# A change to a kernel

A Trainium2 kernel in raw Bass. Each change is traced through the code before it is run; then its result is given, and at the end why.

## The inputs

From the reference program:

~~~python
kernel_name = 'mk_xattn_ffn_d2_seqx_r8_d050d2'
~~~

The reference program's inputs, by name, type and shape:

~~~text
x: float32 [16, 128, 128]
ctx_1024: float32 [16, 128, 128]
fside_BxSx4_0: float32 [16, 128, 4]
L0_xattn_Wq: float32 [1024, 128]
L0_xattn_bq: float32 [1024]
L0_xattn_Wk: float32 [1024, 128]
L0_xattn_bk: float32 [1024]
L0_xattn_Wv: float32 [1024, 128]
L0_xattn_bv: float32 [1024]
L0_xattn_Wo: float32 [128, 1024]
L0_xattn_bo: float32 [128]
L0_xattn_Wg: float32 [16, 8]
L0_xattn_bg: float32 [16]
L0_ffn_w1: float32 [512, 128]
L0_ffn_b1: float32 [512]
L0_ffn_w2: float32 [128, 512]
L0_ffn_b2: float32 [128]
L1_xattn_igate_kernel: float32 [384, 8]
L1_xattn_igate_bias: float32 [8]
L1_xattn_fgate_kernel: float32 [384, 8]
L1_xattn_fgate_bias: float32 [8]
L1_ffn_router_w: float32 [128, 16]
L1_ffn_gate_w: float32 [16, 128, 64]
L1_ffn_up_w: float32 [16, 128, 64]
L1_ffn_down_w: float32 [16, 64, 128]
L1_ffn_shared_gate_w: float32 [128, 128]
L1_ffn_shared_up_w: float32 [128, 128]
L1_ffn_shared_down_w: float32 [128, 128]
~~~

## The kernel

This version passes the check below. Parts that the changes do not touch are left out, as marked.

~~~python
from contextlib import ExitStack
import math
import concourse.bass as bass
from concourse import mybir
F32 = mybir.dt.float32
BF16 = mybir.dt.bfloat16
F16 = mybir.dt.float16
ALU = mybir.AluOpType
ACT = mybir.ActivationFunctionType
AX = mybir.AxisListType
P = 128
B = 16
# ... lines 13 to 16 left out
HG = 4
# ... lines 18 to 28 left out
E1 = 16
FX = 64
EC = E1 * FX // P
# ... lines 32 to 42 left out
NSPLIT = 3
def after(eng, sem, value):
    if isinstance(value, int) and value <= 0:
        return
    eng.wait_ge(sem, value)
# ... lines 48 to 53 left out
    def add(self, ins):
        self.n += 1
        ins.then_inc(self.sem, 1)
    def sync(self):
        self.eng.wait_ge(self.sem, self.n)
    def then(self, ins):
        self.add(ins)
        self.sync()
# ... lines 62 to 72 left out
def build(nc, T, out, stage):
    ctx = ExitStack()
    with ctx:
        def sb(name, shape, dt=F32, where=ctx):
            return where.enter_context(nc.sbuf_tensor(name, shape, dt))
# ... lines 78 to 81 left out
        identb = sb("identb", [P, P], BF16)
# ... lines 83 to 85 left out
        steps = dict(dve=Order(ctx.enter_context(nc.semaphore("dve_order"))),
                     pool=Order(ctx.enter_context(nc.semaphore("pool_order"))),
                     asked=ctx.enter_context(nc.semaphore("sqrt_asked")),
                     shift=sb("ln_shift", [P, B]),
                     shift_ready=ctx.enter_context(nc.semaphore("ln_shift_ready")),
                     dve_xn=ctx.enter_context(nc.semaphore("dve_xn")),
                     act_xn=ctx.enter_context(nc.semaphore("act_xn")),
                     given=ctx.enter_context(nc.semaphore("sqrt_given")),
                     spent=[])
        later = dict(
# ... lines 96 to 104 left out
            rw=sb("rw", [P, E1]),
            moe_w2=sb("moe_w2", [P, 3, 2, NC, P], F16),
            rw2=sb("rw2", [P, 2, E1], F16),
            rowmax=sb("rowmax", [P, B, 1]),
            gk=sb("gk", [P, 3, 2, H1]),
            gb=sb("gb", [P, 2, H1]),
            gate_in=ctx.enter_context(nc.semaphore("gate_in")),
            ffn_in=ctx.enter_context(nc.semaphore("ffn_in")),
            moe_in=ctx.enter_context(nc.semaphore("moe_in")),
# ... lines 114 to 119 stand in the diff
        with for_attention:
            attention_phases(nc, T, sb, for_attention, x_sb, ctx_sb, ctxT2, ident, identb, bnst, mv, rstd,
                             later, steps)
        for name, shape, dt in (("order_i", [P, E1], mybir.dt.int32), ("desc", [P, E1], F32),
                                ("coefT", [P, B, P], BF16), ("spread", [P, EC, 2, FX], BF16)):
            later[name] = sb(name, shape, dt)
        with ExitStack() as for_mlstm:
            ahead = dict(
# ... lines 128 to 131 left out
                kS_in=for_mlstm.enter_context(nc.semaphore("ml_kS_in")),
                rows_set=for_mlstm.enter_context(nc.semaphore("ml_rows_set")),
            )
            if stage >= 2:
                with ExitStack() as scope:
                    ffn_phase(nc, T, sb, scope, x_sb, ctx_sb, ctxT2, ident, identb, bnst, mv, rstd, steps, later,
                              ahead)
            if stage >= 3:
                with ExitStack() as scope:
                    mlstm_phase(nc, T, sb, scope, x_sb, ctx_sb, ctxT2, ident, identb, bnst, mv, rstd, steps, later,
                                ahead)
        if stage >= 4:
            with ExitStack() as scope:
                moe_phase(nc, sb, scope, x_sb, ident, identb, bnst, mv, rstd, steps, later, out)
        else:
            s_out = ctx.enter_context(nc.semaphore("s_out"))
# ... lines 148 to 152 left out
def attention_phases(nc, T, sb, scope, x_sb, ctx_sb, ctxT2, ident, identb, bnst, mv, rstd, later, steps):
# ... lines 154 to 173 left out
    with ExitStack() as prep:
        prepare_phase(nc, T, sb, prep, x_sb, ctx_sb, ctxT2, ident, identb, bnst, mv, rstd, steps, **buf)
    with ExitStack() as loop:
        attention_loop(nc, T, sb, loop, x_sb, ctxT2, identb, ident, bnst, mv, later, steps, **buf)
def prepare_phase(nc, T, sb, scope, x_sb, ctx_sb, ctxT2, ident, identb, bnst, mv, rstd, steps,
# ... lines 179 to 255 left out
    def flat(a):
        return a.rearrange("p g m -> p (g m)")
# ... lines 258 to 263 left out
    def columns_of_places():
        return place[:, :, 0:2].unsqueeze(3).to_broadcast([P, B, 2, GN])
    def spun_bank(c):
        return psB[:, c % 4].rearrange("p (j h) m -> p j (h m)", j=2)
    with nc.Block() as block:
# ... lines 269 to 277 left out
        def _(act):
# ... lines 279 to 283 left out
            nc.scalar.copy(half_of_kinds(0), columns_of_places()).then_inc(kinds_ready, 1)
            def beta_out(t):
                act.wait_ge(beta_psum, t + 1)
                nc.scalar.copy(beta[:, 4 * t:4 * t + 4], psB[:, t]).then_inc(beta_ready, 1)
# ... lines 288 to 306 left out
            def spun_high(c):
# ... lines 308 to 310 left out
                nc.scalar.copy(spun_hi[:, c % 4], psB[:, c % 4].rearrange("p a m -> p (a m)")
# ... lines 312 to 337 left out
            nc.scalar.copy(spin_hi[:], angle[:]).then_inc(spin_hi_ready, 1)
            nc.scalar.preload_act_table(ACT.Exp)
            act.wait_ge(wave_ready, 1)
            nc.scalar.copy(emb2[:, 0, 0], wave[:, 0]).then_inc(emb_hi, 1)
# ... lines 342 to 348 left out
        def _(pool):
# ... lines 350 to 352 left out
            order.add(g.memset(identb[:], 0.0))
# ... lines 354 to 356 left out
            g.affine_select(out=identb[:], in_=identb[:], compare_op=ALU.not_equal, fill=1.0,
# ... lines 358 to 363 left out
            pool.dma_start(bo_in[:], T["L0_xattn_bo"].rearrange("(o n) -> o n", o=1)
                           .to_broadcast([P, P])).then_inc(bias_in, 16)
# ... lines 366 to 371 left out
            order.then(g.tensor_tensor(kron[:], wgp[:].unsqueeze(2).to_broadcast([P, H0, GN]),
                                       delta32[:].unsqueeze(1).to_broadcast([P, H0, GN]), ALU.mult))
            order.then(g.tensor_copy(kron2[:, 0], kron[:]))
            order.add(g.tensor_tensor(kron2[:, 1], kron[:], kron2[:, 0], ALU.subtract))
            pool.wait_ge(lnshift_ready, 1)
            for t in range(4):
                b = 4 * t + 2
                g.tensor_scalar(xn[:, b], x_sb[:, b], mv[:, b, 0:1], rstd[:, b:b + 1],
                                ALU.subtract, ALU.mult).then_inc(xn_pool, 1)
            pool.wait_ge(mix2_ready, 1)
            g.tensor_tensor(mixer[:], mix2[:].unsqueeze(2).to_broadcast([P, H0, HALF, TERMS]),
                            batch8[:].unsqueeze(1).unsqueeze(3).to_broadcast([P, H0, HALF, TERMS]),
                            ALU.mult).then_inc(mixer_ready, 1)
            pool.wait_ge(emb_hi, 1)
            order.add(g.tensor_tensor(emb2[:, 0, 1], wave[:, 0], emb2[:, 0, 0], ALU.subtract))
            pool.wait_ge(spin2_ready, 1)
            order.add(g.tensor_tensor(spin[:].rearrange("p (j q) m -> p j q m", j=2),
                                      spin2[:].rearrange("p (j m) -> p j m", j=2).unsqueeze(2)
                                      .to_broadcast([P, 2, HALF, P]),
                                      batch8[:].unsqueeze(1).unsqueeze(3).to_broadcast([P, 2, HALF, P]), ALU.mult))
        @block.vector
        def _(dve):
# ... lines 394 to 399 left out
            v.tensor_copy(repeat[:].rearrange("p g (k n) -> p g k n", n=GN),
                          ident[:].rearrange("p (g n) -> p g n", n=GN).unsqueeze(2)
                          .to_broadcast([P, NG, NG, GN])).then_inc(repeat_ready, 1)
            dve.wait_ge(box_in, 16)
            order.add(v.tensor_tensor(place[:, :, 0:2], box[:, :, 0:2], box[:, :, 2:4], ALU.add))
            order.add(v.tensor_tensor(place[:, :, 2:4], box[:, :, 2:4], box[:, :, 0:2], ALU.subtract))
# ... lines 406 to 414 left out
            for part in range(NSPLIT):
                order.add(v.tensor_copy(sizes[:, :, 4 * part:4 * part + 4].rearrange("p b (t d) -> p b t d", d=2),
                                        area[:].unsqueeze(3).to_broadcast([P, B, 2, 2])))
            order.sync()
            v.engine_nop().then_inc(sizes_ready, 1)
            order.add(v.tensor_reduce(wave4[:], term[:, 0:12].rearrange("p (a f) -> p f a", a=NSPLIT),
# ... lines 421 to 428 left out
            for a, kind in enumerate((6, 2)):
                order.add(v.tensor_copy(wide[:, a, 0:12].rearrange("h (n t d) -> h n t d", n=NSPLIT, d=2),
                                        wgh[:, kind:kind + 2].unsqueeze(1).unsqueeze(3)
                                        .to_broadcast([H0, NSPLIT, 2, 2])))
            order.add(v.tensor_copy(wide[:, 0, 12:14], wgh[:, 8:9].to_broadcast([H0, 2])))
            for k in range(2):
                order.add(v.tensor_copy(wgk[:, 2 * k:2 * k + 2], wgh[:, 4 * k:4 * k + 2].unsqueeze(2)
                                        .to_broadcast([H0, 2, GN])))
            order.sync()
            v.tensor_copy(wider[:], wide[:].unsqueeze(2).to_broadcast([H0, 2, HALF, TERMS])
# ... lines 439 to 441 left out
            order.then(v.tensor_tensor(picked[:], picks, kind2[:].unsqueeze(1).to_broadcast([P, NG * B * 2, 2]),
# ... lines 443 to 452 left out
            for b in range(2):
                for g in range(NG):
                    order.add(v.tensor_scalar(arg[:, b, g], beta[:, b], alpha[:, b, g:g + 1], gamma[:, b, g:g + 1],
                                              ALU.subtract, ALU.mult))
# ... lines 457 to 472 left out
            order.add(v.tensor_tensor(less_mix[:], less_mix[:], term[:, 13:14], ALU.subtract))
# ... lines 474 to 483 left out
            def low_half(n):
                dve.wait_ge(hi_ready, n + 1)
                hi, lo, up = halves(n)
                v.scalar_tensor_tensor(out=lo, in0=psT[:, n % 3], scalar=up, in1=hi, op0=ALU.mult,
                                       op1=ALU.subtract).then_inc(lo_ready, 1)
# ... lines 489 to 496 left out
            v.scalar_tensor_tensor(out=flat(mix2[:]), in0=flat(mix_hi[:]), scalar=less_mix[:, 0:1],
                                   in1=flat(mix[:, 0]), op0=ALU.mult, op1=ALU.add).then_inc(mix2_ready, 1)
# ... lines 499 to 506 left out
            v.scalar_tensor_tensor(out=rounds[:], in0=rounds[:], scalar=ROUND, in1=turned[:], op0=ALU.subtract,
                                   op1=ALU.subtract).then_inc(rounds_ready, 1)
# ... lines 509 to 513 left out
            v.scalar_tensor_tensor(out=flat(whole[:].rearrange("p b g m -> p (b g) m")),
                                   in0=flat(whole[:].rearrange("p b g m -> p (b g) m")), scalar=ROUND,
                                   in1=flat(turns[:].rearrange("p b g m -> p (b g) m")), op0=ALU.subtract,
                                   op1=ALU.subtract).then_inc(frac_ready, 1)
            for t in range(4):
                for b in range(4 * t, 4 * t + XN_DVE):
                    v.tensor_scalar(xn[:, b], x_sb[:, b], mv[:, b, 0:1], rstd[:, b:b + 1],
                                    ALU.subtract, ALU.mult).then_inc(xn_dve, 1)
# ... lines 522 to 626 left out
def attention_loop(nc, T, sb, scope, x_sb, ctxT2, identb, ident, bnst, mv, later, steps,
                   xT2, wT2, woT, kron2, spin, spun, biasT, bo_row, beta, alpha, gamma, least2,
                   arg, turns, whole, wave, emb2, vx2):
    def sem(name):
        return scope.enter_context(nc.semaphore(name))
# ... lines 632 to 634 left out
    prob = sb("prob", [P, 2, HG, P], F32, scope)
# ... lines 636 to 640 left out
    def bank(name):
        return scope.enter_context(nc.psum_tensor(name, [P, HG, P], F32))
# ... lines 643 to 669 left out
    def flat(a):
        return a.rearrange("p g m -> p (g m)")
    def pair_flat(a):
        return a.rearrange("p b g m -> p (b g m)")
    with nc.Block() as block:
# ... lines 675 to 691 left out
        def _(pool):
            nc.clear_and_free_semaphores(steps["spent"])
            def gated():
                pool.sem_inc(pool_gate, 1)
            def low_emb(g, par):
                pool.wait_ge(emb_hi, g)
                gated()
                nc.gpsimd.tensor_tensor(emb2[:, par, 1], wave[:, par], emb2[:, par, 0],
                                        ALU.subtract).then_inc(emb_lo_odd if par else emb_lo_even, 2)
            def low_gprob(b, u):
                pool.wait_ge(gphi_ready, UN * b + u + 1)
                gated()
                nc.gpsimd.tensor_tensor(gprob2[:, u % 2, 1], gprob[:, u % 2], gprob2[:, u % 2, 0],
                                        ALU.subtract).then_inc(gplo_ready, 1)
            def add_bias(t):
                rows = x_sb[:, 4 * t:4 * t + 4]
# ... lines 708 to 720 left out
        def _(pe):
            mm_ = nc.tensor.matmul
# ... lines 723 to 873 left out
        def _(act):
# ... lines 875 to 886 left out
            def attT_out(b, half, frm):
                act.wait_ge(attT_psum, 2 * b + half + 1)
                after(act, op_psum, b)
                nc.scalar.copy(attT[:, 4 * half:4 * half + 4], aux[frm][:]).then_inc(attT_ready, 1)
            def gprob_hi(b, u):
                act.wait_ge(gprob_ready, UN * b + u + 1)
                after(act, pv_psum, UN * b + u - 1)
                nc.scalar.copy(gprob2[:, u % 2, 0], gprob[:, u % 2]).then_inc(gphi_ready, 1)
# ... lines 895 to 908 left out
            def high_emb(g, par):
                after(act, wave_ready, g - 1)
                after(act, geo_psum, UN * (g - 1))
                nc.scalar.copy(emb2[:, par, 0], wave[:, par]).then_inc(emb_hi, 1)
# ... lines 913 to 962 left out
        def _(dve):
# ... lines 964 to 988 left out
            def v_lo(b, par, half):
                dve.wait_ge(vhi_ready, 2 * b + half + 1)
                v.tensor_tensor(vx2[:, par, 1, 8 * half:8 * half + 8, 0:DK],
                                aux[half][:].rearrange("p a m -> p (a m)").rearrange("p (h e) -> p h e", e=DK),
                                vx2[:, par, 0, 8 * half:8 * half + 8, 0:DK], ALU.subtract).then_inc(v_ready, 1)
# ... lines 994 to 1016 left out
            def fraction(g, par):
                dve.wait_ge(whole_ready, g - 1)
                dve.wait_ge(turns_ready, g - 1)
                v.scalar_tensor_tensor(out=flat(whole[:, par]), in0=flat(whole[:, par]), scalar=ROUND,
                                       in1=flat(turns[:, par]), op0=ALU.subtract,
                                       op1=ALU.subtract).then_inc(frac_ready, 1)
# ... lines 1023 to 1108 left out
def layernorm_all(v, steps, count, order, dve, first, bnst, mv, rstd, eps=LN_EPS):
# ... lines 1110 to 1117 left out
def dve_normalises(v, steps, t, xn, x_sb, mv, rstd):
    for b in range(4 * t, 4 * t + 4 - ACT_XN):
        v.tensor_scalar(xn[:, b], x_sb[:, b], mv[:, b, 0:1], rstd[:, b:b + 1],
                        ALU.subtract, ALU.mult).then_inc(steps["dve_xn"], 1)
# ... lines 1122 to 1131 left out
def stack_part(eng, dest, halves, place, part, sem, chunks=range(GH1)):
    for c in chunks:
        for a in range(2):
            row = HW1 * (2 * c + a)
            at = 64 * a + HW1 * place
            eng.dma_start(dest[at:at + HW1, c], halves[row:row + HW1, part]).then_inc(sem, 16)
def ffn_phase(nc, T, sb, scope, x_sb, ctx_sb, ctxT2, ident, identb, bnst, mv, rstd, steps, later, ahead):
    TG = 4
    NT = B // TG
    BY_ACT = (2, 2, 2, FC)
    def sem(name):
        return scope.enter_context(nc.semaphore(name))
# ... lines 1144 to 1163 left out
    psY = [scope.enter_context(nc.psum_tensor(f"psFY{i}", [P, TG * P], F32)) for i in range(2)]
# ... lines 1165 to 1174 left out
    with nc.Block() as block:
        @block.sync
        def _(sp):
            gk, gb, w_in = later["gk"], later["gb"], later["gate_in"]
            for k, name in enumerate(("L1_xattn_igate", "L1_xattn_fgate")):
                with nc.allow_non_contiguous_dma(reason="small gate weights, once"):
                    sp.dma_start(gk[:, :, k], T[name + "_kernel"].rearrange("(s p) h -> p s h", p=P)).then_inc(w_in, 16)
                sp.dma_start(gb[:, k], T[name + "_bias"].rearrange("(o h) -> o h", o=1)
                             .to_broadcast([P, H1])).then_inc(w_in, 16)
# ... lines 1184 to 1192 left out
        def _(act):
# ... lines 1194 to 1196 left out
            nc.scalar.copy(q1T[:], psW[:, :, 0:P]).then_inc(qT_ready, 1)
            act_normalises(nc, act, steps, 1, xn, x_sb, rstd)
            act.wait_ge(qT_psum, 2)
            nc.scalar.copy(q2T[:], psW[:, :, 0:P]).then_inc(qT_ready, 1)
# ... lines 1201 to 1220 left out
            for t in range(NT):
# ... lines 1222 to 1224 left out
                nc.scalar.activation(xf[:, t % 2], psY[t % 2][:], ACT.Identity, bias=sc2[:, 1:2],
# ... lines 1226 to 1229 left out
            nc.scalar.copy(ahead["v2"][:, 0, :, :, 0:HW1], ctx_sb[:].rearrange("p b (h e) -> p b h e", h=H1))
        @block.vector
        def _(dve):
# ... lines 1233 to 1244 left out
            order.then(v.tensor_tensor(rowmax, rowmax, mv[:, :, 0], ALU.subtract))
# ... lines 1246 to 1251 left out
            def quant_bias(bias, sc, rc):
# ... lines 1253 to 1255 left out
                order.then(v.tensor_scalar(bias, bias, ROUND, None, ALU.subtract))
                order.then(v.tensor_tensor(bias, bias, sc, ALU.mult))
            for t in range(NT):
                dve.wait_ge(xf_ready, t + 1)
                order.then(v.tensor_scalar(xf[:, t % 2], xf[:, t % 2], 255.0, ROUND, ALU.min, ALU.add))
                v.tensor_scalar(xq[:, TG * t:TG * t + TG].rearrange("p b d -> p (b d)"), xf[:, t % 2], ROUND,
                                None, ALU.subtract).then_inc(xq_ready, 1)
# ... lines 1263 to 1275 left out
            def whole(t):
                order.sync()
                dve.wait_ge(hr_ready, sum(BY_ACT[:t + 1]))
                v.tensor_scalar(hq[:, t], hid[:, t], ROUND, 255.0, ALU.subtract, ALU.min).then_inc(hq_ready, 1)
# ... lines 1280 to 1304 left out
        def _(pe):
            mm_ = nc.tensor.matmul
            def widest(k):
                pe.wait_ge(top_ready, k + 1)
                mm_(psR[:], top[:, k:k + 1].to_broadcast([P, P]), ident[:], start=True,
                    stop=True).then_inc(top_psum, 1)
            for k, q in enumerate((q1, q2)):
# ... lines 1312 to 1314 left out
                for c in range(FC):
                    mm = nc.tensor.transpose(psW[:, c, 0:P], q[:, c], identb[:])
# ... lines 1317 to 1327 left out
            for t in range(NT):
                pe.wait_ge(xq_ready, t + 1)
                for c in range(FC):
# ... lines 1331 to 1333 left out
                    mm_(psH[n % 2][:], q1T[:, c], xq[:, TG * t:TG * t + TG], start=True,
                        stop=True).then_inc(h_psum, 1)
            widest(1)
            def second(t):
# ... lines 1338 to 1340 left out
                for c in range(FC):
                    mm = mm_(psY[t % 2][:], q2T[:, c], hq[:, t, c], start=(c == 0), stop=(c == FC - 1))
# ... lines 1343 to 1355 left out
def mlstm_phase(nc, T, sb, scope, x_sb, ctx_sb, ctxT2, ident, identb, bnst, mv, rstd, steps, later, ahead):
# ... lines 1357 to 1362 left out
    def sem(name):
        return scope.enter_context(nc.semaphore(name))
# ... lines 1365 to 1378 left out
    peak3 = sb("peak3", [P, NSPLIT, P], BF16, scope)
    gain3 = sb("gain3", [P, NSPLIT, P], BF16, scope)
# ... lines 1381 to 1399 left out
    with ExitStack() as prep, nc.Block() as block:
# ... lines 1401 to 1412 left out
        def _(sp):
# ... lines 1414 to 1416 left out
            sp.wait_ge(parts_ready, NSPLIT)
            sp.wait_ge(ahead["rows_set"], 2)
            for part in range(NSPLIT):
                sp.dma_start(rows_of(rowX, part), peak3[:, part]).then_inc(peak_in, 16)
        @block.gpsimd
        def _(pool):
# ... lines 1423 to 1434 left out
            order.then(g.tensor_tensor(gain_left[:], gain[:], gain3[:, 0], ALU.subtract))
            order.then(g.tensor_copy(gain3[:, 1], gain_left[:]))
            order.then(g.tensor_tensor(gain_left[:], gain_left[:], gain3[:, 1], ALU.subtract))
            g.tensor_copy(gain3[:, 2], gain_left[:]).then_inc(gain_parts, 1)
        @block.scalar
        def _(act):
# ... lines 1441 to 1444 left out
            for t in range(4):
                act.wait_ge(qT_psum, t + 1)
                nc.scalar.copy(qT2[:, 0, 4 * t:4 * t + 4], psT[t % 2][:]).then_inc(qhi_ready, 1)
# ... lines 1448 to 1459 left out
            for part in range(NSPLIT):
                act.dma_start(rows_of(rowW, NSPLIT + part), gain3[:, part]).then_inc(gain_in, 16)
        @block.vector
        def _(dve):
# ... lines 1464 to 1468 left out
            v.scalar_tensor_tensor(out=gk2[:, 1], in0=flat_gk, scalar=W_UP, in1=gk2[:, 0], op0=ALU.mult,
                                   op1=ALU.subtract).then_inc(gk_ready, 1)
# ... lines 1471 to 1477 left out
            for t in range(4):
                dve.wait_ge(qhi_ready, t + 1)
                v.tensor_tensor(qT2[:, 1, 4 * t:4 * t + 4], psT[t % 2][:], qT2[:, 0, 4 * t:4 * t + 4],
                                ALU.subtract).then_inc(qlo_ready, 1)
            dve.wait_ge(gate_psum, 1)
            for k in range(2):
                for odd in range(2):
                    v.scalar_tensor_tensor(out=gates[:, k, odd].rearrange("p r j c -> p c (r j)"),
                                           in0=psI[:, HALF * odd:HALF * odd + HALF, k].rearrange("p c r j -> p c (r j)"),
                                           scalar=1.0 / W_UP, in1=gb_turned[:, k].unsqueeze(1).to_broadcast([P, HALF, H1]),
# ... lines 1488 to 1493 left out
            order.then(v.tensor_tensor(low[:], low[:], soft[:], ALU.subtract))
            order.then(v.tensor_tensor_scan(csum[:], ones[:], low[:], 0.0, ALU.mult, ALU.add))
            v.tensor_tensor(gain[:], psF[:, 0], csum[:], ALU.subtract).then_inc(gain_ready, 1)
# ... lines 1497 to 1500 left out
            for part in range(NSPLIT):
                v.tensor_copy(peak3[:, part], peak[:]).then_inc(parts_ready, 1)
                dve.wait_ge(parts_ready, part + 1)
                if part < NSPLIT - 1:
                    order.then(v.tensor_tensor(peak[:], peak[:], peak3[:, part], ALU.subtract))
        @block.tensor
        def _(pe):
            mm_ = nc.tensor.matmul
            def gate_products(b, s, src):
                for x_part, w_part in PARTS:
                    mm = mm_(psI[:, place(b)], src[:, x_part, b],
# ... lines 1512 to 1536 left out
    with ExitStack() as loop, nc.Block() as block:
# ... lines 1538 to 1545 left out
        def flat(a):
            return a.rearrange("p j n -> p (j n)")
        @block.gpsimd
        def _(pool):
            order = steps["pool"].on(pool)
            made_at = (2, 4, 6, 8, 10)
            order.add(nc.gpsimd.tensor_tensor(v2[:, 1, :, :, 0:HW1], ctx_sb[:].rearrange("p b (h e) -> p b h e", h=H1),
                                              v2[:, 0, :, :, 0:HW1], ALU.subtract))
            def routing_constants(b):
                spread, order_i = later["spread"], later["order_i"]
                if b == made_at[0]:
# ... lines 1557 to 1563 stand in the diff
                    part = made_at.index(b) - 2
                    order.then(nc.gpsimd.affine_select(out=spread[:], in_=spread[:], compare_op=ALU.not_equal,
# ... lines 1566 to 1572 stand in the diff
                    nc.gpsimd.tensor_tensor(cmat2[:, b % 3, 1, g], cmat[:, b % 2, g], cmat2[:, b % 3, 0, g],
                                            ALU.subtract).then_inc(clo_ready, 1)
                routing_constants(b)
            for t in range(4):
                bs = slice(4 * t, 4 * t + 4)
                pool.wait_ge(y_ready, t + 1)
                nc.gpsimd.tensor_tensor(x_sb[:, bs], x_sb[:, bs], xn[:, bs], ALU.add).then_inc(x_ready, 1)
        @block.tensor
        def _(pe):
            mm_ = nc.tensor.matmul
            def exponents(b):
                for g in range(G):
                    n = G * b + g
                    after(pe, d_ready, n - RING + 1)
                    mm_(psA[n % RING][:], identb[:], future[:].unsqueeze(1).to_broadcast([P, GH, P]), start=True,
                        stop=False, skip_group_check=True)
                if b == 0:
                    pe.wait_ge(peak_in, 16 * NSPLIT)
                    pe.wait_ge(gain_in, 16 * NSPLIT)
                for j in range(GH):
                    for g in range(G):
                        at = 32 * (2 * (b % 2) + g)
                        mm = mm_(psA[(G * b + g) % RING][:, j], rowW[at:at + 2 * NSPLIT, j, b // 2],
                                 rowX[at:at + 2 * NSPLIT, j, b // 2], start=False, stop=(j == GH - 1),
# ... lines 1597 to 1599 left out
            def scores(b):
                after(pe, c_ready, G * b + 1 - RING + 1)
                for j in range(GH):
                    for g in range(G):
                        at = 64 * g
                        mm = mm_(psS[(G * b + g) % RING][:, j], kS[at:at + STACK, j, b], qS[at:at + STACK, j, b],
# ... lines 1606 to 1608 left out
            def values(b):
                pe.wait_ge(clo_ready, G * b + G)
                after(pe, n_ready, b - 1)
                for h in range(H1):
                    for c_part, v_part in PARTS:
                        mm = mm_(psN[b % 2][:, h], cmat2[:, b % 3, c_part, h % 2, h // 2], v2[:, v_part, b, h],
# ... lines 1615 to 1628 left out
        def _(act):
            def decays(b):
                for g in range(G):
                    n = G * b + g
                    act.wait_ge(a_psum, n + 1)
                    after(act, c_ready, n - G + 1)
                    nc.scalar.activation(decay[:, g], psA[n % RING][:], ACT.Exp).then_inc(d_ready, 1)
            def high(b, g):
                act.wait_ge(c_ready, G * b + g + 1)
                after(act, n_psum, b - 2)
                nc.scalar.copy(cmat2[:, b % 3, 0, g], cmat[:, b % 2, g]).then_inc(chi_ready, 1)
            def sums(b):
                act.wait_ge(n_psum, b + 1)
                nc.scalar.copy(num[:, b], psN[b % 2][:]).then_inc(n_ready, 1)
# ... lines 1643 to 1653 left out
        def _(dve):
            v = nc.vector
            def weigh(b, g):
# ... lines 1657 to 1659 left out
                after(dve, clo_ready, n - 2 * G + 1)
                v.scalar_tensor_tensor(out=flat(cmat[:, b % 2, g]), in0=flat(psS[n % RING][:]), scalar=HW1 ** -0.5,
                                       in1=flat(decay[:, g]), op0=ALU.mult, op1=ALU.mult).then_inc(c_ready, 1)
            def squares(b):
                par = b % 2
                dve.wait_ge(n_ready, b + 1)
                after(dve, ms_ready, b - 1)
# ... lines 1667 to 1671 left out
            def low_weights(n):
                raw, hi, lo = expert_halves(later)[n]
                dve.wait_ge(later["moe_hi"], n + 1)
                v.scalar_tensor_tensor(out=lo, in0=raw, scalar=W_UP, in1=hi, op0=ALU.mult,
                                       op1=ALU.subtract).then_inc(later["moe_lo"], 1)
# ... lines 1677 to 1710 left out
            for t in range(4):
                bs = slice(4 * t, 4 * t + 4)
                v.tensor_tensor(xn[:, bs].rearrange("p b (h e) -> p b h e", h=H1), num[:, bs, :, 0:HW1],
                                factor[:, bs].unsqueeze(3).to_broadcast([P, 4, H1, HW1]),
# ... lines 1715 to 1720 left out
def moe_phase(nc, sb, scope, x_sb, ident, identb, bnst, mv, rstd, steps, later, out):
    TG = 4
    NT = B // TG
    K3 = NSPLIT * E1
    RING = 4
    BANKS = 2
# ... lines 1727 to 1729 left out
    def sem(name):
        return scope.enter_context(nc.semaphore(name))
    w2 = later["moe_w2"]
    rw2 = later["rw2"]
    desc, coefT, spread, const_ready = (later[k] for k in ("desc", "coefT", "spread", "moe_const"))
    xn = sb("xn4", [P, B, P], F32, scope)
    xT2 = sb("xTe2", [P, 2, B, P], F16, scope)
    prob = sb("prob4", [P, B, E1], F32, scope)
    best = sb("best", [P, B], F32, scope)
# ... lines 1739 to 1745 stand in the diff
    inter2 = sb("inter2", [P, RING, 2, TG * P], F16, scope)
    sh_g = sb("sh_g", [P, NT, TG * P], F32, scope)
    sh_u = sb("sh_u", [P, NT, TG * P], F32, scope)
    sh_inter = sb("sh_inter", [P, NT, TG * P], F32, scope)
    sh_inter2 = sb("sh_inter2", [P, NT, 2, TG * P], F16, scope)
    psG = [scope.enter_context(nc.psum_tensor(f"psEG{i}", [P, TG * P], F32)) for i in range(BANKS)]
    psU = [scope.enter_context(nc.psum_tensor(f"psEU{i}", [P, TG * P], F32)) for i in range(BANKS)]
    psC = [scope.enter_context(nc.psum_tensor(f"psEC{i}", [P, TG * P], F32)) for i in range(BANKS)]
    psY = [scope.enter_context(nc.psum_tensor(f"psEY{i}", [P, TG, P], F32)) for i in range(2)]
    psR = psC[0][:, 0:B * E1].rearrange("p (b e) -> p b e", b=B)
# ... lines 1756 to 1758 left out
    coef_ready, coef_psum, coefT_ready = sem("moe_coef_ready"), sem("moe_coef_psum"), sem("moe_coefT_ready")
    sh_read, sh_made, sh_hi, sh_lo = (sem(n) for n in ("moe_sh_read", "moe_sh_made", "moe_sh_hi", "moe_sh_lo"))
    gu_psum, g_ready, prod_ready, c_psum, inter_ready, hi_ready, lo_ready, down_done, y_ready, stored = (
        sem(n) for n in ("moe_gu_psum", "moe_g_ready", "moe_prod_ready", "moe_c_psum", "moe_inter_ready",
                         "moe_hi_ready", "moe_lo_ready", "moe_down_done", "moe_y_ready", "moe_stored"))
# ... lines 1764 to 1770 stand in the diff
    def flat(a):
        return a.rearrange("p b d -> p (b d)")
    with nc.Block() as block:
        @block.sync
        def _(sp):
# ... lines 1776 to 1781 left out
        def _(pool):
# ... lines 1783 to 1785 left out
            def shared_low(t):
                pool.wait_ge(sh_hi, t + 1)
                nc.gpsimd.tensor_tensor(sh_inter2[:, t, 1], sh_inter[:, t], sh_inter2[:, t, 0],
                                        ALU.subtract).then_inc(sh_lo, 1)
            def low(n):
                ring = n % RING
                pool.wait_ge(hi_ready, n + 1)
                nc.gpsimd.tensor_tensor(inter2[:, ring, 1], inter[:, ring], inter2[:, ring, 0],
                                        ALU.subtract).then_inc(lo_ready, 1)
# ... lines 1795 to 1806 left out
        def _(act):
# ... lines 1808 to 1811 left out
            for t in range(NT):
                act.wait_ge(xT_psum, t + 1)
                nc.scalar.copy(xT2[:, 0, TG * t:TG * t + TG], turned(t)).then_inc(xhi_ready, 1)
            act.wait_ge(shifted, 1)
            nc.scalar.activation(prob[:], rest[:], ACT.Exp, scale=1.0 / W_UP).then_inc(exp_ready, 1)
            nc.scalar.preload_act_table(ACT.Silu)
            def shared(t):
                act.wait_ge(gu_psum, t + 1)
                nc.scalar.activation(sh_g[:, t], psG[t % BANKS][:], ACT.Silu, scale=1.0 / W_UP)
                nc.scalar.copy(sh_u[:, t], psU[t % BANKS][:]).then_inc(sh_read, 1)
            def shared_high(t):
                act.wait_ge(sh_made, t + 1)
# ... lines 1824 to 1830 stand in the diff
                nc.scalar.activation(act_g[:, n % RING], psG[n % BANKS][:], ACT.Silu,
                                     scale=1.0 / W_UP).then_inc(g_ready, 1)
            def high(n):
                act.wait_ge(inter_ready, n + 1)
                if n >= RING:
                    act.wait_ge(down_done, downs(n - RING))
                nc.scalar.copy(inter2[:, n % RING, 0], inter[:, n % RING]).then_inc(hi_ready, 1)
            for t in range(NT):
                shared(t)
            for n in range(BANKS):
# ... lines 1841 to 1846 left out
            for n in range(EC * NT):
                t, e = divmod(n, EC)
                if n >= BANKS:
                    gate(n)
                if n:
                    high(n - 1)
                if t < NT - 1 and e == SHARED_AT + 2:
                    shared_high(t + 1)
            high(EC * NT - 1)
        @block.vector
# ... lines 1857 to 1862 stand in the diff
            for t in range(NT):
                dve.wait_ge(xhi_ready, t + 1)
                v.tensor_tensor(xT2[:, 1, TG * t:TG * t + TG], turned(t), xT2[:, 0, TG * t:TG * t + TG],
                                ALU.subtract).then_inc(xlo_ready, 1)
            wide = [P, B, E1]
            def over(col):
                return col[:].unsqueeze(2).to_broadcast(wide)
            dve.wait_ge(r_psum, 1)
# ... lines 1871 to 1877 stand in the diff
                                                      in0=pick[:, 0].rearrange("p b e -> p (b e)"), scalar=-1e30,
                                                      in1=rest[:].rearrange("p b e -> p (b e)"),
                                                      op0=ALU.mult, op1=ALU.add))
                    order.then(v.tensor_reduce(best[:], key[:], AX.X, ALU.max))
                    order.then(v.tensor_tensor(key[:], key[:], over(best), ALU.is_equal))
                else:
                    order.then(v.tensor_scalar(key[:], rest[:], 0.0, None, ALU.is_equal))
                order.then(v.tensor_tensor(key[:], key[:], desc[:].unsqueeze(1).to_broadcast(wide), ALU.mult))
                order.then(v.tensor_reduce(best[:], key[:], AX.X, ALU.max))
                order.then(v.tensor_tensor(pick[:, k], key[:], over(best), ALU.is_equal))
            dve.wait_ge(exp_ready, 1)
            order.add(v.tensor_reduce(best[:], prob[:], AX.X, ALU.add))
            order.then(v.tensor_tensor(pick[:, 0], pick[:, 0], pick[:, 1], ALU.add))
            order.add(v.tensor_tensor(prob[:], prob[:], pick[:, 0], ALU.mult))
# ... lines 1892 to 1900 stand in the diff
                xs = flat(x_sb[:, TG * t:TG * t + TG])
                v.scalar_tensor_tensor(out=xs, in0=flat(psY[t % 2][:]), scalar=W_UP ** -2, in1=xs,
                                       op0=ALU.mult, op1=ALU.add).then_inc(y_ready, 1)
            for n in range(EC * NT):
                t, e = divmod(n, EC)
                dve.wait_ge(g_ready, n + 1)
                v.tensor_tensor(prod[:, n % RING], act_g[:, n % RING], psU[n % BANKS][:],
# ... lines 1908 to 1911 left out
                dve.wait_ge(c_psum, n + 1)
                after(dve, lo_ready, n - RING + 1)
                v.tensor_tensor(inter[:, n % RING], prod[:, n % RING], psC[n % BANKS][:],
                                ALU.mult).then_inc(inter_ready, 1)
            dve.wait_ge(lo_ready, EC * NT - 2)
            for n in (EC * NT - 2, EC * NT - 1):
                dve.wait_ge(hi_ready, n + 1)
                v.tensor_tensor(inter2[:, n % RING, 1], inter[:, n % RING], inter2[:, n % RING, 0],
                                ALU.subtract).then_inc(lo_ready, 1)
            residual(NT - 1)
        @block.tensor
        def _(pe):
            mm_ = nc.tensor.matmul
# ... lines 1925 to 1932 left out
            for b in range(B):
                for x_part, w_part in PARTS:
                    mm = mm_(psR[:, b], xT2[:, x_part, b], rw2[:, w_part], start=(b == 0 and x_part + w_part == 0),
                             stop=(b == B - 1 and x_part == 1), skip_group_check=True)
            mm.then_inc(r_psum, 1)
            def products(e, t, bank):
                for kind, banks in ((0, psG), (1, psU)):
                    for w_part, x_part in PARTS:
                        mm = mm_(banks[bank][:], w2[:, kind, w_part, e], xT2[:, x_part, TG * t:TG * t + TG],
                                 start=(w_part + x_part == 0), stop=(w_part == 1))
                mm.then_inc(gu_psum, 1)
            def down(t, e, halves, begin, end):
                for j in range(TG):
                    for i_part, w_part in PARTS:
                        mm = mm_(psY[t % 2][:, j], halves[:, i_part, j * P:(j + 1) * P], w2[:, 2, w_part, e],
# ... lines 1948 to 1950 left out
            def shared(t):
                after(pe, sh_read, t - BANKS + 1)
                products(NC - 1, t, t % BANKS)
            def shared_down(t):
                pe.wait_ge(sh_lo, t + 1)
                if t == 0:
                    pe.wait_ge(coefT_ready, NT)
                if t < NT - 1:
                    after(pe, y_ready, t - 1)
                down(t, NC - 1, sh_inter2[:, t], t < NT - 1, False)
            def routed(n):
                if n < BANKS:
                    pe.wait_ge(sh_read, NT + n - BANKS + 1)
                else:
                    pe.wait_ge(prod_ready, n - BANKS + 1)
                products(n % EC, n // EC, n % BANKS)
            def coefficients(n):
# ... lines 1968 to 1976 stand in the diff
                    after(pe, y_ready, t - 1)
                pe.wait_ge(lo_ready, n + 1)
                down(t, e, inter2[:, n % RING], t == NT - 1 and e == 0, e == EC - 1)
# ... lines 1980 to 1986 stand in the diff
            for n in range(BANKS):
                routed(n)
# ... lines 1989 to 2008 stand in the diff
                routed_down(n)
_INS = ['x', 'ctx_1024', 'fside_BxSx4_0', 'L0_xattn_Wq', 'L0_xattn_bq', 'L0_xattn_Wk', 'L0_xattn_bk',
        'L0_xattn_Wv', 'L0_xattn_bv', 'L0_xattn_Wo', 'L0_xattn_bo', 'L0_xattn_Wg', 'L0_xattn_bg',
        'L0_ffn_w1', 'L0_ffn_b1', 'L0_ffn_w2', 'L0_ffn_b2', 'L1_xattn_igate_kernel', 'L1_xattn_igate_bias',
        'L1_xattn_fgate_kernel', 'L1_xattn_fgate_bias', 'L1_ffn_router_w', 'L1_ffn_gate_w', 'L1_ffn_up_w',
# ... lines 2014 to 2031 left out
~~~

## The check

Each version is built for the chip and then run in the instruction-level simulator with its race detector on. The run must end, and the outputs must be finite and agree with the reference within bounds. A version can fail by a data race, a semaphore race, a deadlock, NaN or inf, wrong values, a read of memory that it has not written, or a refusal by the build. The simulator fills memory that was never written with NaN and refuses most reads of bytes that still belong to an earlier tile.

## Change 1, to the kernel above

~~~diff
--- before.py
+++ after.py
@@ -114,6 +114,7 @@
             moe_hi=ctx.enter_context(nc.semaphore("moe_hi")),
             moe_lo=ctx.enter_context(nc.semaphore("moe_lo")),
             moe_const=ctx.enter_context(nc.semaphore("moe_const")),
+            spread_in=ctx.enter_context(nc.semaphore("moe_spread_in")),
             q_ready=ctx.enter_context(nc.semaphore("ffn_q_ready")),
         )
         for_attention = ExitStack()
@@ -1557,7 +1558,6 @@
                     order.add(nc.gpsimd.iota(order_i[:], pattern=[[-1, E1]], base=E1, channel_multiplier=0))
                     order.add(nc.gpsimd.memset(spread[:], 0.0))
                 if b == made_at[1]:
-                    order.add(nc.gpsimd.memset(later["coefT"][:], 0.0))
                     order.sync()
                     nc.gpsimd.tensor_copy(later["desc"][:], order_i[:]).then_inc(later["moe_const"], 1)
                 if b in made_at[2:]:
@@ -1566,7 +1566,9 @@
                                                        fill=1.0, base=-E1 * part,
                                                        pattern=[[-2, EC], [-1, 2], [0, FX]], channel_multiplier=1))
                 if b == made_at[-1]:
-                    pool.sem_inc(later["moe_const"], 1)
+                    order.sync()
+                    pool.dma_start(spread[P // 2:P // 2 + NSPLIT * E1], spread[0:NSPLIT * E1]
+                                   ).then_inc(later["spread_in"], 16)
             for b in range(B):
                 for g in range(G):
                     pool.wait_ge(chi_ready, G * b + g + 1)
@@ -1739,7 +1741,7 @@
     key = sb("key", [P, B, E1], F32, scope)
     pick = sb("pick", [P, 2, B, E1], F32, scope)
     rest = sb("rest", [P, B, E1], F32, scope)
-    coef3 = sb("coef3", [P, B, NSPLIT, E1], BF16, scope)
+    coef3 = sb("coef3", [P, B, 2, NSPLIT + 1, E1], BF16, scope)
     act_g = sb("act_g", [P, RING, TG * P], F32, scope)
     prod = sb("prod", [P, RING, TG * P], F32, scope)
     inter = sb("inter", [P, RING, TG * P], F32, scope)
@@ -1764,7 +1766,7 @@
     def turned(t):
         return psG[t % 2][:].rearrange("p (b d) -> p b d", b=TG)
     def coef_bank(t):
-        return flat(psY[1 - t % 2][:]).bitcast(BF16)[0:K3, TG * P * (t // 2):TG * P * (t // 2) + TG * P]
+        return flat(psY[1 - t % 2][:]).bitcast(BF16)[:, TG * P * (t // 2):TG * P * (t // 2) + TG * P]
     def downs(n):
         t, e = divmod(n, EC)
         return (EC + 1) * t + e + (2 if t < NT - 1 or e >= EC - 2 else 1)
@@ -1824,7 +1826,7 @@
                 nc.scalar.copy(sh_inter2[:, t, 0], sh_inter[:, t]).then_inc(sh_hi, 1)
             def coefT_out(t):
                 act.wait_ge(coef_psum, t + 1)
-                nc.scalar.copy(flat(coefT[0:K3, TG * t:TG * t + TG]), coef_bank(t)).then_inc(coefT_ready, 1)
+                nc.scalar.copy(flat(coefT[:, TG * t:TG * t + TG]), coef_bank(t)).then_inc(coefT_ready, 1)
             def gate(n):
                 act.wait_ge(gu_psum, NT + n + 1)
                 after(act, prod_ready, n - RING + 1)
@@ -1857,6 +1859,7 @@
         def _(dve):
             v = nc.vector
             order = steps["dve"].on(dve)
+            order.add(v.memset(coef3[:, :, :, NSPLIT], 0.0))
             layernorm_all(v, steps, 5, order, dve, B - TG, bnst, mv, rstd)
             for t in range(NT):
                 dve_normalises(v, steps, t, xn, x_sb, mv, rstd)
@@ -1871,7 +1874,7 @@
             order.then(v.tensor_reduce(best[:], psR, AX.X, ALU.max))
             order.then(v.tensor_tensor(rest[:], psR, over(best), ALU.subtract))
             dve.sem_inc(shifted, 1)
-            dve.wait_ge(const_ready, 2)
+            dve.wait_ge(const_ready, 1)
             for k in range(2):
                 if k:
                     order.then(v.scalar_tensor_tensor(out=key[:].rearrange("p b e -> p (b e)"),
@@ -1892,9 +1895,9 @@
             order.then(v.reciprocal(best[:], best[:]))
             order.then(v.tensor_tensor(prob[:], prob[:], over(best), ALU.mult))
             for part in range(NSPLIT):
-                order.then(v.tensor_copy(coef3[:, :, part], prob[:]))
+                order.then(v.tensor_copy(coef3[:, :, :, part], prob[:].unsqueeze(2).to_broadcast([P, B, 2, E1])))
                 if part < NSPLIT - 1:
-                    order.then(v.tensor_tensor(prob[:], prob[:], coef3[:, :, part], ALU.subtract))
+                    order.then(v.tensor_tensor(prob[:], prob[:], coef3[:, :, 0, part], ALU.subtract))
             v.engine_nop().then_inc(coef_ready, 1)
             def residual(t):
                 dve.wait_ge(down_done, (EC + 1) * (t + 1))
@@ -1968,9 +1971,11 @@
                 t, e = divmod(n, EC)
                 if e == 0:
                     pe.wait_ge(coefT_ready, t + 1)
-                after(pe, inter_ready, n - BANKS + 1)
-                mm_(psC[n % BANKS][:], spread[:, e].rearrange("k a f -> k (a f)"), coefT[:, TG * t:TG * t + TG],
-                    start=True, stop=True).then_inc(c_psum, 1)
+                after(pe, inter_ready, n)
+                for z in range(BANKS):
+                    rows = slice(z * P // 2, z * P // 2 + K3)
+                    mm_(psC[(n + z) % BANKS][:], spread[rows, e + z].rearrange("k a f -> k (a f)"),
+                        coefT[rows, TG * t:TG * t + TG], start=True, stop=True).then_inc(c_psum, 1)
             def routed_down(n):
                 t, e = divmod(n, EC)
                 if e == 0:
@@ -1980,7 +1985,7 @@
             def turn_coefficients(t):
                 for j in range(TG):
                     mm = nc.tensor.transpose(coef_bank(t)[:, P * j:P * j + P],
-                                             coef3[:, TG * t + j].rearrange("p k e -> p (k e)"), identb[:])
+                                             coef3[:, TG * t + j].rearrange("p z k e -> p (z k e)"), identb[:])
                 mm.then_inc(coef_psum, 1)
             for t in range(NT):
                 shared(t)
@@ -1989,20 +1994,21 @@
             pe.wait_ge(coef_ready, 1)
             turn_coefficients(0)
             turn_coefficients(1)
-            pe.wait_ge(const_ready, 2)
-            for n in range(BANKS):
-                coefficients(n)
+            pe.wait_ge(const_ready, 1)
+            pe.wait_ge(later["spread_in"], 16)
+            coefficients(0)
             for t in (2, 3):
                 pe.wait_ge(coefT_ready, t - 1)
                 turn_coefficients(t)
             for n in range(EC * NT):
                 if n >= BANKS:
                     routed(n)
-                    coefficients(n)
                 if n >= LAG:
                     if (n - LAG) % EC == 0 and n - LAG < EC * (NT - 1):
                         shared_down((n - LAG) // EC)
                     routed_down(n - LAG)
+                if n >= BANKS and n % BANKS == 0:
+                    coefficients(n)
             for n in range(EC * NT - LAG, EC * NT):
                 if n == EC * NT - 2:
                     shared_down(NT - 1)
~~~

### Trace

1. The hunks, in order.
- A new semaphore `later["spread_in"]`.
- The Pool memset of `coefT` goes.
- The second `moe_const` increment becomes a Pool DMA of `spread[0:48]` into `spread[64:112]`.
- `coef3` becomes `[P, 16, 2, 4, 16]`.
- `coef_bank` and `coefT_out` take all 128 partitions.
- A DVE memset of `coef3[:, :, :, 3]` is added.
- DVE waits for `const_ready` 1.
- The split copies write both z halves.
- `coefficients(n)` issues two matmuls, on rows 0:48 and 64:112, into both `psC` banks.
- The transposes take 128 columns.
- PE waits for `const_ready` 1 and `spread_in` 16, calls `coefficients(0)` once, and in the loop calls it for even n, after the down products.

2. `spread`. The memset runs at b=2. The selects at b=6, 8, 10 have part 0, 1, 2 and set p = 16·part + 2c + a to 1, so only rows 0 to 47 hold ones. Is the last select done before the DMA reads? It goes through `order.then`, and `order.sync()` follows. The DMA writes partitions 64 to 111, starts at 64, and has 2048 contiguous bytes a row. Source and destination are disjoint, no accumulate or cast is asked, and nothing writes `spread` later. PE waits with `pe.wait_ge(later["spread_in"], 16)`. The Trainium skill's DMA page says that only the full 16 means that all data has landed, and this semaphore serves one DMA only.

3. `moe_const`. Its remaining increment is the `desc` copy at b=4. The `order.sync()` kept before that copy covers the `iota`. DVE reads `desc` after count 1. The removed `pool.sem_inc` had announced `spread`; apart from Pool itself, only PE reads `spread` among the printed lines, and it now has `spread_in`. No printed wait for 2 is left.

4. `coefT` without a memset: does any read meet unwritten bytes? `coefT_out(t)` writes `coefT[:, 4t:4t+4]` on all 128 partitions, for t = 0..3. The matmuls read rows 0:48 and 64:112 of the same blocks after `coefT_ready >= t + 1`. The source bank is written in full: each transpose has 2·4·16 = 128 input columns and so 128 output partitions, and four of them fill 512 bf16 columns. Closed by the full-height transpose.

5. `coef3` contents. Parts 0 to 2 are written for both z by the broadcast copy: output `[P,16,2,16]`, input `prob` unsqueezed to the same shape. The subtraction reads `coef3[:, :, 0, part]`, `[P,16,16]`, like `prob`. Slot 3 is the memset. `order.add` counts it, and each later `order.then` waits for the whole count, so the memset is complete before `engine_nop().then_inc(coef_ready, 1)`. After the transpose, row z·64 + 16·part + e holds expert e's part. Rows 64:112 thus repeat rows 0:48, which matches the copied `spread`.

6. The memset is now DVE's first write in this phase. Could it hit bytes that the previous phase still reads? It sits in a new `nc.Block()`, after the previous block has closed. How a block closes is not in the printed lines, and no fault can be drawn from it. Growth is 4096 − 1536 = 2560 bytes a partition; the SBUF total cannot be formed.

7. PSUM of the transposes. t=0 uses the first half of `psY[1]`, t=1 the first half of `psY[0]`, t=2 the second half of `psY[1]`, t=3 the second half of `psY[0]`. Now all four quadrants are touched. Does PE write `psY[1]` for t=2 while ACT reads t=0 there? `pe.wait_ge(coefT_ready, t - 1)` gives 1 for t=2 and 2 for t=3, so the reads are over. `shared_down(0)` waits for `coefT_ready` 4 before its products enter `psY[0]`. Input and output are both bf16.

8. Legality of the pair. z=0: `spread[0:48, e]` is `[48,128]` and `coefT[0:48, ...]` is 48 by 512. z=1: both operands start at partition 64. The skill's TensorE page allows starts of 0/32/64/96. 48 rows from 64 end at 111. The two outputs are different banks, `psC[0]` and `psC[1]`, so the ban on two row tiles writing one bank is not met. Index e+z reaches 6+1 = 7, below EC=8, and even e keeps both in one t.

9. Bank reuse in `psC`. n=0: `after` with 0 returns. `psR` lies in `psC[0]`; DVE's reads of it precede `coef_ready`, for which PE has waited. n=2: needs `inter_ready` 2, so inter(0) and inter(1) have read both banks. n=16: needs 16, so inter(14) and inter(15). n=30: needs 30. DVE's `c_psum >= n + 1` is met by z=n%2 of the pair; matmuls complete in program order. Counts: 16 pairs give 32, and DVE's last wait is 32.

10. Deadlock: down products now come before `coefficients(n)`. At n, `routed(n)` waits for `prod_ready` n−1, which needs DVE step n−2; its coefficients came at n−2 or before. `routed_down(n-LAG)` waits for lo(n−LAG), thus inter(n−LAG). LAG's line is left out. The tail must contain n = EC·NT−2 for `shared_down(NT - 1)` to be issued at all, so LAG is at least 2. Index n−LAG is at most n−2, whose coefficients exist already. ACT reaches high(n−LAG) after gate(n−LAG+1), whose products are issued.

11. Now `coefficients(n)` waiting for inter(n−1). For even n, the coefficients of n−1 came with n−2. gate(n−1) follows high(n−3) on ACT, which waits for down(n−7). That down sits at iteration n−7+LAG, at or before n while LAG ≤ 7. For n=4, inter(3) needs `c_psum` 4, supplied at n=2. For n=30, inter(29) needs 30, supplied at n=28. A LAG above 7 would starve old code too: `high` needs down(m−4) for `RING` 4, while `routed(n)` needs gate(n−2), hence high(n−4), hence down(n−8).

12. `residual(t)` on DVE waits for nine downs more per t, the last at iteration k = 8t+7+LAG. Its call site is left out. Suppose it stands in step m before inter(m). The old order put `coefficients(k)`, waiting for inter(k−2), ahead of that down, so it required k−2 < m. The new order requires only inter(k'−1) for the largest even k' ≤ k−1, so k'−1 ≤ k−2 < m. This is no tighter.

13. `shared_down(t)` waits for `sh_lo` t+1. ACT makes that high half in tile t−1 at e = SHARED_AT+2, after high of an index at most 8t−2, whose coefficients PE has issued by 8t+LAG. Pool's order of `shared_low` and `low` is left out. `y_ready` t−1 concerns tile t−2, well behind. The loop's last pair is at n=30; the tail only issues downs.

14. Weighing. No step gave a failure. The riskiest new access is the pair writing both `psC` banks, closed by `after(pe, inter_ready, n)`; the next is the read of `spread[64:112]`, closed by the wait for 16. Doubt remains over hidden lines: Pool's order and the space total. The forecast is that the version passes.

Verdict before the run: it passes the check (chance of passing: 87 in 100).

### Result

The version passed the check. It also gave the right result on a Trainium2 chip.

## Why change 1 passed

A near version failed with a data race:

~~~text
RaceCondition: Single-core race (core 0)
READ(order_i) without proper synchronization with prior op WRITE(order_i) which is Pool instruction #140, but this READ is only synchronized with Pool instructions through #139.
Prior Instruction I-5415 :  PL Iota out=[dt.int32@order_i_set:[[16, 128], [1, 16]]] pattern=[[-1, 16]] base=16 channel_multiplier=0  update:S[pool_order]++1
Current Instruction I-5425 :  PL TensorCopy out=[dt.float32@desc_set:[[16, 128], [1, 16]]] in=[dt.int32@order_i_set:[[16, 128], [1, 16]]]  update:S[moe_const]++1
~~~

From that version to this one:

~~~diff
--- before.py
+++ after.py
@@ -1559,4 +1559,5 @@
                     order.add(nc.gpsimd.memset(spread[:], 0.0))
                 if b == made_at[1]:
+                    order.sync()
                     nc.gpsimd.tensor_copy(later["desc"][:], order_i[:]).then_inc(later["moe_const"], 1)
                 if b in made_at[2:]:
~~~

It could most easily have broken at the `desc` copy. The change deletes `order.add(nc.gpsimd.memset(later["coefT"][:], 0.0))`, and the `order.sync()` beside it looks like that memset's own wait. It is also what orders the earlier `order.add(nc.gpsimd.iota(order_i[:], ...))` before `tensor_copy(later["desc"][:], order_i[:])`. `add` only counts and increments; `sync` waits for the count.

The near version differs by that one line. Its message names the pair: the read of `order_i` in I-5425 against the iota I-5415, Pool instruction #140, with synchronization only through #139.

The deciding rule comes from the message: program order on Pool does not order a read after a write. The GPSIMD page gives the ground, that consecutive Pool instructions are no barrier between Q7 cores, but it describes a read of a different core's partitions. Both instructions here cover 128 partitions, so each core would reread its own share; whether the near version harms a chip is not run.

Other new dependencies are also covered, among them: the wait for `spread_in` 16 for the copied rows, full-height transposes behind `coefT_ready` for `coefT`, and `after(pe, inter_ready, n)` for the two `psC` banks.

The trace in hindsight. The forecast was right. Step 3 decided the point that the near version tests: "The `order.sync()` kept before that copy covers the `iota`". The weighing ranked the `psC` pair and the `spread` copy as riskier and left this wait out.

The recounts hold: 2560 bytes of growth, 512 bf16 columns, rows 64 to 111, 16 pairs giving 32, and the `LAG` bound of 7 in both orders. 

Steps 10 to 13 lean on left-out lines: the value of `LAG`, the call site of `residual`, and Pool's order of `shared_low` and `low`. Step 6 leaves the block boundary and the SBUF total open. The pass settles that the build fits and does not deadlock, and the correct chip result supports it there too.

To carry over. When a change removes a Pool instruction that stands just before an `order.sync()`, list every earlier `order.add` that the sync also covers, and keep the wait if a following Pool instruction reads any of those results.
